# A change to a kernel

A Trainium2 kernel in raw Bass. Each change is traced through the code before it is run; then its result is given, and at the end why.

## The inputs

From the reference program:

~~~python
kernel_name = 'mk_adaln_ffn_d1_seqx_r8_f92179'
_drawn_inputs = setup_inputs
def setup_inputs(seed: int=0):
    np.random.seed(seed)
    _w = jnp.asarray
    def _rec_inputs():
        import jax
        import jax.numpy as jnp
        _rk = jax.random.key(seed)
        x = 7.22e-05 + 1 * jax.random.normal(jax.random.fold_in(_rk, 1), (16, 128, 256), jnp.float32)
        _lenS = 128 - jax.random.randint(jax.random.fold_in(_rk, 7), (16,), 0, max(1, 128 // 4) + 1, jnp.int32)
        _lenS2 = 128 - jax.random.randint(jax.random.fold_in(_rk, 8), (16,), 0, max(1, 128 // 4) + 1, jnp.int32)
        cond_2048 = jax.random.bernoulli(jax.random.fold_in(_rk, 11), 0.5063, (16, 256)).astype(jnp.float32)
        return (x, cond_2048)
    x, cond_2048 = _rec_inputs()
    def _L0_cond_setup():
        import jax, jax.numpy as jnp
        import numpy as np
        NH = 8
        NEG = -1e+30
        key = jax.random.key(seed)
        k1, k2, k3, k4 = jax.random.split(key, 4)
        B, D, T = (4, 128, 256)
        x = jax.random.normal(k1, (B, D, T), dtype=jnp.float32)
        mask = jax.random.randint(k2, (B, T), 0, 2).astype(jnp.float32)
        lim = float(np.sqrt(6.0 / (D + D)))
        Wq = jax.random.uniform(k3, (D, D), dtype=jnp.float32, minval=-lim, maxval=lim)
        Wo = jax.random.uniform(k4, (D, D), dtype=jnp.float32, minval=-lim, maxval=lim)
        return {'x': x, 'mask': mask, 'Wq': Wq, 'Wo': Wo}
    _L0_cond_all = _L0_cond_setup()
    _L0_cond_in = {k: v for k, v in _L0_cond_all.items() if k in ('Wq', 'Wo')}
    del _L0_cond_all
    def _L0_ffn_setup():
        import jax, jax.numpy as jnp
        import numpy as np
        B, S, H, I, E = (2, 256, 256, 176, 8)
        TOP_K = 2
        key = jax.random.key(seed)
        k0, k1, k2, k3, k4 = jax.random.split(key, 5)
        scale = float(np.sqrt(2.0 / (H + I)))
        return {'hidden_states': jax.random.normal(k0, (B, S, H), dtype=jnp.float32), 'router_w': jax.random.normal(k1, (E, H), dtype=jnp.float32) * H ** (-0.5), 'gate_w': jax.random.normal(k2, (E, I, H), dtype=jnp.float32) * scale, 'up_w': jax.random.normal(k3, (E, I, H), dtype=jnp.float32) * scale, 'down_w': jax.random.normal(k4, (E, H, I), dtype=jnp.float32) * scale}
    _L0_ffn_all = _L0_ffn_setup()
    _L0_ffn_in = {k: v for k, v in _L0_ffn_all.items() if k in ('router_w', 'gate_w', 'up_w', 'down_w')}
    del _L0_ffn_all
    return {'x': x, 'cond_2048': cond_2048, 'L0_cond_Wq': _L0_cond_in['Wq'], 'L0_cond_Wo': _L0_cond_in['Wo'], 'L0_ffn_router_w': _L0_ffn_in['router_w'], 'L0_ffn_gate_w': _L0_ffn_in['gate_w'], 'L0_ffn_up_w': _L0_ffn_in['up_w'], 'L0_ffn_down_w': _L0_ffn_in['down_w']}
def setup_inputs(seed=0):
    import zlib
    import numpy as np
    out = dict(_drawn_inputs(seed))
    spreads = {}
    factors = {}
    for name, (base, spread) in spreads.items():
        noise = np.random.default_rng([zlib.crc32(name.encode()), seed]).standard_normal(out[name].shape)
        drawn = base * np.exp(spread * noise) if base else spread * noise
        out[name] = jnp.asarray(drawn.astype(out[name].dtype))
    for name, factor in factors.items():
        out[name] = (out[name] * factor).astype(out[name].dtype)
    return out
~~~

## The kernel

This version passes the check below. Parts that the changes do not touch are left out, as marked.

~~~python
from contextlib import ExitStack
import concourse.bass as bass
from concourse import mybir
F32 = mybir.dt.float32
BF16 = mybir.dt.bfloat16
I32 = mybir.dt.int32
U32 = mybir.dt.uint32
ALU = mybir.AluOpType
ACT = mybir.ActivationFunctionType
AX = mybir.AxisListType
P = 128
NEG = -1e30
NH = 8
DK = P // NH
RING = 3
SRING = 6
LEFT = [0, 1, 2, 0, 1, 0]
RIGHT = [0, 0, 0, 1, 1, 2]
LEFT_RUNS = [(0, 0, 3), (3, 0, 2), (5, 0, 1)]
RIGHT_RUNS = [(0, 0, 1), (1, 0, 1), (2, 0, 2), (4, 1, 2)]
ROW_MASK = len(LEFT) * DK
ROW_MAX = ROW_MASK + 1
ROWS1 = ROW_MASK + 1
ROWS2 = ROW_MAX + 2
STACK_DMAS = len(LEFT_RUNS) + len(RIGHT_RUNS) + 1
def adaln_ffn(nc, x, cond, wqT, woT, routerT, guT, dnT, out):
    B, D, T = x.shape
    E = routerT.shape[1]
    I2 = guT.shape[2]
    I = I2 // 2
    IR = I - P
    NT = T // P
    V1 = DK + 1
    TOK = B * D
    SLOT_TILES = TOK // P + E - 1
    NS = SLOT_TILES
    assert D == P and NT == 2 and B == 16
    ctx = ExitStack()
    with ctx:
        def sb(name, shape, dt=F32):
            return ctx.enter_context(nc.sbuf_tensor(name, shape, dt))
        def sem(name):
            return ctx.enter_context(nc.semaphore(name))
        def sems(name, n):
            return [sem(f"{name}{i}") for i in range(n)]
        bank = [ctx.enter_context(nc.psum_tensor(f"bank{i}", [P, 512], F32)) for i in range(8)]
        parts_dram = [nc.dram_tensor(f"parts_dram{r}", [2, 3, DK, NH, T], BF16, kind="Internal").ap() for r in range(RING)]
        mask_dram = nc.dram_tensor("mask_dram", [B, 2, NH, T], BF16, kind="Internal").ap()
        rows_dram = nc.dram_tensor("rows_dram", [TOK, 2 * T], F32, kind="Internal").ap()
        ident = sb("ident", [P, P])
        ident_b = sb("ident_b", [P, P], BF16)
        before = sb("before", [P, P], BF16)
# ... lines 53 to 68 left out
        mask2 = sb("mask2", [B, 2, T], BF16)
        cond_all = sb("cond_all", [P, B, T])
        x_sb = sb("x_sb", [P, B, T])
        q_sb = sb("q_sb", [P, RING, T])
        rest = sb("rest", [P, T])
        parts = sb("parts", [P, RING, 2, 3, T], BF16)
        stack = [sb(f"stack{r}", [P, 2, NH, T], BF16) for r in range(RING)]
        v_sb = sb("v_sb", [P, RING, NT, NH, V1])
        row_max = sb("row_max", [P, 2, NT, NH // 2])
        neg_max = sb("neg_max", [P, 2, NT, 2, NH // 2], BF16)
        neg_rows = sb("neg_rows", [NH, 2, T], BF16)
        probs = sb("probs", [P, 2, NT, T])
        rsum = sb("rsum", [P, NT, NH])
        ctx_sb = sb("ctx_sb", [P, NT, P])
        ctxT = sb("ctxT", [P, T])
        h_sb = sb("h_sb", [P, RING, T])
# ... lines 85 to 90 left out
        first = sb("first", [P, B])
# ... lines 92 to 127 left out
        y_sb = [sb(f"y_sb{r}", [P, T]) for r in range(SRING)]
        consts_made = sem("consts_made")
        iotas_made = sem("iotas_made")
        cond_in = sem("cond_in")
        cond_all_in = sem("cond_all_in")
        weights_in = sem("weights_in")
        router_in = sem("router_in")
        experts_in = sem("experts_in")
        x_first_in = sem("x_first_in")
        x_rest_in = sem("x_rest_in")
        bias_made = sem("bias_made")
        mask_out = sem("mask_out")
# ... lines 140 to 144 left out
        parts_out = sems("parts_out", RING)
        stack_in = sems("stack_in", RING)
        vt_done = sem("vt_done")
        vt_copied = sem("vt_copied")
# ... lines 149 to 154 left out
        max_in = sems("max_in", 2)
        s2_done = sem("s2_done")
        exp_done = sem("exp_done")
        pv_done = sem("pv_done")
        recip_done = sem("recip_done")
        norm_done = sem("norm_done")
        ctxT_done = sem("ctxT_done")
        ctxT_copied = sem("ctxT_copied")
# ... lines 163 to 168 left out
        lg_copied = sem("lg_copied")
# ... lines 170 to 192 left out
            def __init__(self, c, j, n, items, peeled):
                self.c, self.j, self.n, self.items, self.peeled = c, j, n, items, peeled
            def has(self, d):
                return not self.peeled or 0 <= self.c + d < self.items
            def first(self, d, k):
                return self.peeled and self.c + d < k
            def at(self, d, times=1, plus=0):
                if self.peeled:
                    return times * (self.c + d) + plus
                return self.j * (self.n * times) + (times * (self.c + d) + plus)
            def slot(self, d):
                return (self.c + d) % self.n
            def use(self, d, times=1, plus=0):
                k = times * ((self.c + d) // self.n) + plus
                return k if self.peeled else self.j * times + k
        def run_steps(eng, step, n, items, first, loops, last):
            for c in range(first):
                step(Step(c, 0, n, items, True))
            with eng.Fori(0, loops) as j:
                for u in range(n):
                    step(Step(first + u, j, n, items, False))
            for c in range(first + n * loops, last):
                step(Step(c, 0, n, items, True))
        def attention_steps(eng, step):
            run_steps(eng, step, RING, B, 2, 4, B + 2)
        def expert_steps(eng, step):
            run_steps(eng, step, SRING, NS, 4, 3, NS + 3)
        block = ctx.enter_context(nc.Block())
        @block.gpsimd
        def _(pool):
            g = nc.gpsimd
            n_waits = [0]
            def wait_step(semaphore, value):
                pool.wait_ge(semaphore, value)
                if not isinstance(value, int):
                    n_waits[0] += 1
                    g.tensor_tensor(idle[:, n_waits[0]:n_waits[0] + 1], one_e[0:1, 0:1], one_e[0:1, 0:1], ALU.add)
            g.memset(ident[:, :], 0.0).then_inc(consts_made, 1)
            g.memset(before[:, :], 1.0).then_inc(consts_made, 1)
            g.memset(ones_b[:, :], 1.0).then_inc(consts_made, 1)
            pool.wait_ge(consts_made, 3)
            g.affine_select(out=ident[:, :], in_=ident[:, :], compare_op=ALU.not_equal, fill=1.0, base=0,
                            pattern=[[-1, P]], channel_multiplier=1).then_inc(consts_made, 1)
            g.affine_select(out=before[:, :], in_=before[:, :], compare_op=ALU.is_gt, fill=0.0, base=0,
                            pattern=[[1, P]], channel_multiplier=-1).then_inc(consts_made, 1)
            pool.wait_ge(consts_made, 5)
            g.tensor_copy(ident_b[:, :], ident[:, :]).then_inc(consts_made, 1)
            pool.wait_ge(consts_made, 6)
            for k in range(RING):
                g.memset(stack[k][ROW_MASK:P, :, :, :], 1.0).then_inc(consts_made, 1)
            pool.wait_ge(consts_made, 6 + RING)
            g.memset(v_sb[:, :, :, :, :], 1.0).then_inc(consts_made, 1)
            g.memset(one_e[:, :], 1.0).then_inc(consts_made, 1)
            pool.wait_ge(consts_made, 11)
            pool.wait_ge(cond_all_in, 16)
            def make_parts(st, d):
                k, pt = st.slot(d), parts[:, st.slot(d)]
                wait_step(q_copied, st.at(d, 1, 1))
                if not st.first(d, RING):
                    wait_step(parts_out[k], st.use(d, 96))
                g.tensor_copy(pt[:, 0, 0, :], q_sb[:, k, :]).then_inc(parts_step, 1)
                wait_step(parts_step, st.at(d, 3, 1))
                g.tensor_tensor(rest[:, :], q_sb[:, k, :], pt[:, 0, 0, :], ALU.subtract).then_inc(parts_step, 1)
                wait_step(parts_step, st.at(d, 3, 2))
                g.tensor_copy(pt[:, 0, 1, :], rest[:, :]).then_inc(parts_step, 1)
                wait_step(parts_step, st.at(d, 3, 3))
                g.tensor_tensor(pt[:, 0, 2, :], rest[:, :], pt[:, 0, 1, :], ALU.subtract).then_inc(parts_made, 1)
                wait_step(parts_made, st.at(d, 4, 1))
                b = st.at(d)
                mask = cond_all[:, bass.ds(b, 1), :].rearrange("p o t -> p (o t)")
                for p in range(3):
                    g.tensor_tensor(pt[:, 1, p, :], pt[:, 0, p, :], mask, ALU.mult).then_inc(parts_made, 1)
            make_parts(Step(0, 0, RING, B, True), 0)
            make_parts(Step(1, 0, RING, B, True), 0)
            def step(st):
                if st.has(2):
                    make_parts(st, 2)
            attention_steps(pool, step)
            def iota(ap, pattern, base=0, per_partition=0):
                g.iota(ap, pattern, base=base, channel_multiplier=per_partition,
                       allow_small_or_imprecise_dtypes=True).then_inc(iotas_made, 1)
# ... lines 274 to 285 left out
            def slot_step(st):
# ... lines 287 to 297 left out
                if st.has(0):
# ... lines 299 to 303 left out
                    g.indirect_dma_start(got[c][:, :], None, rows_dram[:, :],
                                         bass.IndirectOffsetOnAxis(ap=take[c][:, 0:1], axis=0)).then_inc(got_in[c], 16)
            run_steps(pool, slot_step, SRING, NS, SRING, 2, NS + SRING)
            for c in range(SRING):
                pool.wait_ge(y_out[c], 16 * len(range(c, NS, SRING)))
        @block.sync
        def _(sp):
            sp.dma_start(wq_sb[:, :], wqT).then_inc(weights_in, 16)
            sp.dma_start(x_sb[:, 0:2, :], x[0:2].rearrange("b d t -> d b t")).then_inc(x_first_in, 16)
            sp.dma_start(x_sb[:, 2:B, :], x[2:B].rearrange("b d t -> d b t")).then_inc(x_rest_in, 16)
            sp.dma_start(cond_sb[:, :], cond).then_inc(cond_in, 16)
            sp.dma_start(cond_all[:, :, :].rearrange("p b t -> p (b t)"),
                         cond.rearrange("(o b) t -> o (b t)", o=1).to_broadcast([P, B * T])).then_inc(cond_all_in, 16)
            sp.dma_start(wo_sb[:, :], woT).then_inc(weights_in, 16)
            sp.dma_start(rt_sb[:, :, :], routerT.rearrange("(k p) e -> p k e", p=P)).then_inc(router_in, 16)
            sp.wait_ge(bias_made, 2)
            for h in range(NH):
                sp.dma_start(mask_dram[:, :, h, :], mask2[:, :, :]).then_inc(mask_out, 16)
            def ready(st, *values):
                return values if st.peeled else [sp.snap(a) for a in values]
            def write_parts(st, d):
                k = st.slot(d)
                sp.wait_ge(parts_made, st.at(d, 4, 4))
                for side in range(2):
                    for p in range(3):
                        sp.dma_start(parts_dram[k][side, p].rearrange("k h t -> h k t"),
                                     parts[:, k, side, p, :]).then_inc(parts_out[k], 16)
            def read_stack(st, d):
                k = st.slot(d)
                b, = ready(st, st.at(d))
                if not st.first(d, RING):
                    sp.wait_ge(s2_done, st.at(d - RING, NH, NH))
                sp.dma_start(stack[k][ROW_MASK:ROW_MASK + 1, :, :, :],
                             mask_dram[bass.ds(b, 1), :, :, :]).then_inc(stack_in[k], 16)
                sp.wait_ge(parts_out[k], st.use(d, 96, 96))
                for side, runs in enumerate((LEFT_RUNS, RIGHT_RUNS)):
                    for row, p, n in runs:
                        sp.dma_start(stack[k][row * DK:(row + n) * DK, side, :, :],
                                     parts_dram[k][side, p:p + n].rearrange("p k h t -> (p k) h t")).then_inc(stack_in[k], 16)
            def write_max(st, d, half):
                sp.wait_ge(neg_copied, st.at(d, 2, half + 1))
                for p in range(2):
                    n = NH // 2
                    sp.dma_start(stack[st.slot(d)][ROW_MAX + p:ROW_MAX + p + 1, 1, half * n:half * n + n, :],
                                 neg_rows[p * n:p * n + n, half, :]).then_inc(max_in[half], 16)
            write_parts(Step(0, 0, RING, B, True), 0)
            sp.wait_ge(mask_out, 16 * NH)
            read_stack(Step(0, 0, RING, B, True), 0)
            write_parts(Step(1, 0, RING, B, True), 0)
            for k in range(NT):
                sp.dma_start(gu_sb[:, k, :, :], guT[:, k * P:(k + 1) * P, :].rearrange("e p i -> p e i")).then_inc(experts_in, 16)
            sp.dma_start(dn_sb[:, :, :], dnT[:, 0:P, :].rearrange("e i t -> i e t")).then_inc(experts_in, 16)
            sp.dma_start(dn2_sb[:, :, :], dnT[:, P:I, :].rearrange("e i t -> i e t")).then_inc(experts_in, 16)
            sp.dma_start(rows_dram[:, T:2 * T], x.rearrange("b d t -> (b d) t")).then_inc(x_out, 16)
            def step(st):
                if st.has(1):
                    read_stack(st, 1)
                if st.has(-1):
                    write_max(st, -1, 1)
                if st.has(2):
                    write_parts(st, 2)
                if st.has(-2):
                    t, copied = ready(st, st.at(-2, P), st.at(-2, 1, 1))
                    sp.wait_ge(h_copied, copied)
                    sp.dma_start(rows_dram[bass.ds(t, P), 0:T], h_sb[:, st.slot(-2), :]).then_inc(h_out[st.slot(-2)], 16)
                if st.has(0):
                    write_max(st, 0, 0)
            attention_steps(sp, step)
        @block.tensor
        def _(pe):
            t_ = nc.tensor
            def project_q(st, d):
                if st.first(d, 3):
                    pe.wait_ge(x_first_in if st.first(d, 2) else x_rest_in, 16)
                b = st.at(d)
                if not st.first(d, 1):
                    pe.wait_ge(q_copied, st.at(d))
                t_.matmul(bank[5][:, 0:T], wq_sb[:, :], x_sb[:, bass.ds(b, 1), :].rearrange("p o t -> p (o t)"), start=True, stop=True).then_inc(q_done, 1)
            def turn_values(st, d):
                pe.wait_ge(q_copied, st.at(d, 1, 1))
                if not st.first(d, 2):
                    pe.wait_ge(neg_copied, st.at(d - 2, 2, 2))
                elif not st.first(d, 1):
                    pe.wait_ge(vt_copied, 1)
                for k in range(NT):
                    mm = t_.transpose(bank[6][:, k * P:(k + 1) * P], q_sb[:, st.slot(d), k * P:(k + 1) * P], ident[:, :])
                mm.then_inc(vt_done, 1)
            def turn_max(st, d, half):
                pe.wait_ge(neg_made, st.at(d, 2, half + 1))
                last = d + (2 if half == 1 else 1)
                last = min(st.c + last, B) if st.peeled else st.at(last)
                pe.wait_ge(vt_copied, last if half == 1 else (min(st.c + d + 2, B) if st.peeled else st.at(d, 1, 2)))
                if half == 0 and not st.first(d, 1):
                    pe.wait_ge(neg_copied, st.at(d, 2))
                to = bank[6][:, :].bitcast(BF16)
                for q in range(NT):
                    mm = t_.transpose(to[0:NH, q * P:(q + 1) * P],
                                      neg_max[:, half, q, :, :].rearrange("p a h -> p (a h)"), ident_b[:, :])
                mm.then_inc(neg_turned, 1)
            def scores_for_max(st, h):
                k = st.slot(0)
                if h == 0:
                    pe.wait_ge(stack_in[k], st.use(0, 16 * STACK_DMAS, 16 * STACK_DMAS))
                if h >= 2 or not st.first(0, 1):
                    pe.wait_ge(max_done, st.at(0, NH, h - 1))
                for q in range(NT):
                    mm = t_.matmul(bank[h % 2][:, q * T:(q + 1) * T], stack[k][0:ROWS1, 1, h, q * P:(q + 1) * P],
                                   stack[k][0:ROWS1, 0, h, :], start=True, stop=True)
                mm.then_inc(s1_done, 1)
            def scores_for_exp(st, h):
                k = st.slot(-1)
                if h % 4 == 0:
                    pe.wait_ge(max_in[h // 4], st.at(-1, 32, 32))
                if h >= 2 or not st.first(-1, 1):
                    pe.wait_ge(exp_done, st.at(-1, NH, h - 1))
                for q in range(NT):
                    mm = t_.matmul(bank[2 + h % 2][:, q * T:(q + 1) * T], stack[k][0:ROWS2, 0, h, q * P:(q + 1) * P],
                                   stack[k][0:ROWS2, 1, h, :], start=True, stop=True)
                mm.then_inc(s2_done, 1)
            def apply_probs(st, h):
                pe.wait_ge(exp_done, st.at(-1, NH, h + 1))
                if h == 0:
                    if not st.first(-1, 1):
                        pe.wait_ge(norm_done, st.at(-1))
                    pe.wait_ge(vt_copied, st.at(-1, 1, 1))
                for q in range(NT):
                    for k in range(NT):
                        o = (q * NH + h) * V1
                        mm = t_.matmul(bank[4][:, o:o + V1], probs[:, h % 2, k, q * P:(q + 1) * P],
                                       v_sb[:, st.slot(-1), k, h, :], start=(k == 0), stop=(k == NT - 1))
                mm.then_inc(pv_done, 1)
            def turn_context(st):
                pe.wait_ge(norm_done, st.at(-2, 1, 1))
                if not st.first(-2, 1):
                    pe.wait_ge(lg_copied, st.at(-2))
                for k in range(NT):
                    mm = t_.transpose(bank[7][:, k * P:(k + 1) * P], ctx_sb[:, k, :], ident[:, :])
                mm.then_inc(ctxT_done, 1)
            def project_out(st):
                pe.wait_ge(ctxT_copied, st.at(-2, 1, 1))
                t_.matmul(bank[7][:, 0:T], wo_sb[:, :], ctxT[:, :], start=True, stop=True).then_inc(h_done, 1)
            def turn_hidden(st):
                pe.wait_ge(h_copied, st.at(-2, 1, 1))
                for k in range(NT):
                    mm = t_.transpose(bank[7][:, k * P:(k + 1) * P], h_sb[:, st.slot(-2), k * P:(k + 1) * P], ident[:, :])
                mm.then_inc(hT_done, 1)
            def router(st):
                pe.wait_ge(hT_copied, st.at(-2, 1, 1))
                for k in range(NT):
                    mm = t_.matmul(bank[7][:, 0:E], hT[:, k, :], rt_sb[:, k, :], start=(k == 0), stop=(k == NT - 1))
                mm.then_inc(lg_done, 1)
            pe.wait_ge(weights_in, 32)
            pe.wait_ge(router_in, 16)
            pe.wait_ge(consts_made, 10)
            s0 = Step(0, 0, RING, B, True)
            project_q(s0, 0)
            project_q(s0, 1)
            turn_values(s0, 0)
            def step(st):
                if st.has(2):
                    project_q(st, 2)
                if st.has(-1):
                    turn_max(st, -1, 1)
                for h in range(NH):
                    if h == 1 and st.has(-2):
                        turn_context(st)
                    if h == 2 and st.has(1):
                        turn_values(st, 1)
                    if h == 3 and st.has(-2):
                        project_out(st)
                    if h == 5 and st.has(-2):
                        turn_hidden(st)
                    if h == 6 and st.has(0):
                        turn_max(st, 0, 0)
                    if h == 7 and st.has(-2):
                        router(st)
                    if st.has(0):
                        scores_for_max(st, h)
                    if st.has(-1):
                        scores_for_exp(st, h)
                        if h >= 1:
                            apply_probs(st, h - 1)
                if st.has(-1):
                    apply_probs(st, NH - 1)
            attention_steps(pe, step)
            pe.wait_ge(onehot_made, 1)
            hot = onehot_b[:, :, :].rearrange("p b e -> p (b e)")
# ... lines 491 to 493 left out
            for b in range(B):
                mm = t_.matmul(bank[1][:, 0:E], ones_b[:, :], onehot_b[:, b, :], start=(b == 0), stop=(b == B - 1))
            mm.then_inc(ranks_done, 1)
            pe.wait_ge(cols_made, 1)
            for b in range(B):
# ... lines 499 to 503 left out
            def expert_of(st, d):
                m = st.at(d)
                return pe.value_load(expert_i[0:1, bass.ds(m, 1)], min_val=0, max_val=E - 1)
# ... lines 507 to 546 left out
        def _(act):
            a = nc.scalar
            def copy_q(st, d):
                pe_b = bank[5][:, 0:T]
                act.wait_ge(q_done, st.at(d, 1, 1))
                if not st.first(d, RING):
                    act.wait_ge(parts_made, st.at(d - RING, 4, 4))
                    act.wait_ge(vt_done, st.at(d - RING, 1, 1))
                a.copy(q_sb[:, st.slot(d), :], pe_b).then_inc(q_copied, 1)
            def exponential(st, h):
                act.wait_ge(s2_done, st.at(-1, NH, h + 1))
                if h >= 2 or not st.first(-1, 1):
                    act.wait_ge(pv_done, st.at(-1, NH, h - 1))
                a.activation(probs[:, h % 2, :, :].rearrange("p k t -> p (k t)"), bank[2 + h % 2][:, 0:NT * T], ACT.Exp,
                             scale=float(DK) ** -0.5).then_inc(exp_done, 1)
            s0 = Step(0, 0, RING, B, True)
            copy_q(s0, 0)
            copy_q(s0, 1)
            def step(st):
                for h in range(NH):
                    if st.has(-1):
                        exponential(st, h)
                    if h == 0 and st.has(2):
                        copy_q(st, 2)
                    if h == 1 and st.has(-2):
                        act.wait_ge(ctxT_done, st.at(-2, 1, 1))
                        a.copy(ctxT[:, :], bank[7][:, 0:T]).then_inc(ctxT_copied, 1)
                    if h == 3 and st.has(-2):
                        act.wait_ge(h_done, st.at(-2, 1, 1))
                        if not st.first(-2, RING):
                            act.wait_ge(h_out[st.slot(-2)], st.use(-2, 16))
                        a.copy(h_sb[:, st.slot(-2), :], bank[7][:, 0:T]).then_inc(h_copied, 1)
                    if h == 5 and st.has(-2):
                        act.wait_ge(hT_done, st.at(-2, 1, 1))
                        a.copy(hT[:, :, :].rearrange("p k d -> p (k d)"), bank[7][:, 0:T]).then_inc(hT_copied, 1)
                    if h == 7 and st.has(-2):
                        act.wait_ge(lg_done, st.at(-2, 1, 1))
                        b = st.at(-2)
                        a.copy(logits[:, bass.ds(b, 1), :].rearrange("p a e -> p (a e)"), bank[7][:, 0:E]).then_inc(lg_copied, 1)
            attention_steps(act, step)
            act.wait_ge(gap_made, 1)
            a.activation(gate[:, :], gap[:, :], ACT.Exp).then_inc(gap_exp, 1)
            def slot_step(st):
# ... lines 590 to 600 left out
                if st.has(-2):
# ... lines 602 to 605 left out
                    a.copy(actT[:, m2, 0, :], bank[3][:, 0:P])
                    a.copy(actT[0:IR, m2, 1, :], bank[3][0:IR, P:2 * P]).then_inc(a_copied, 1)
            expert_steps(act, slot_step)
        @block.vector
        def _(dve):
            v = nc.vector
            dve.wait_ge(cond_in, 16)
            v.tensor_scalar(mask2[:, 0, :], cond_sb[:, :], -NEG, NEG, ALU.mult, ALU.add).then_inc(bias_made, 1)
            v.tensor_copy(mask2[:, 1, :], cond_sb[:, :]).then_inc(bias_made, 1)
            dve.wait_ge(consts_made, 10)
            def copy_values(st, d):
                dve.wait_ge(vt_done, st.at(d, 1, 1))
                v.tensor_copy(v_sb[:, st.slot(d), :, :, 0:DK],
                              bank[6][:, 0:T].rearrange("p (k h c) -> p k h c", k=NT, h=NH)).then_inc(vt_copied, 1)
            def copy_max(st, d, half):
                dve.wait_ge(neg_turned, st.at(d, 2, half + 1))
                if not st.first(d, 1):
                    dve.wait_ge(max_in[half], st.at(d, 32))
                v.tensor_copy(neg_rows[:, half, :], bank[6][:, :].bitcast(BF16)[0:NH, 0:T]).then_inc(neg_copied, 1)
            def negate_max(st, half):
                dve.wait_ge(max_done, st.at(0, NH, 4 * half + 4))
                v.tensor_scalar(neg_max[:, half, :, 0, :], row_max[:, half, :, :], -1.0, None, ALU.mult).then_inc(neg_hi_made, 1)
                dve.wait_ge(neg_hi_made, st.at(0, 2, half + 1))
                v.scalar_tensor_tensor(out=neg_max[:, half, :, 1, :], in0=row_max[:, half, :, :], scalar=-1.0,
                                       in1=neg_max[:, half, :, 0, :], op0=ALU.mult, op1=ALU.subtract).then_inc(neg_made, 1)
            copy_values(Step(0, 0, RING, B, True), 0)
            def step(st):
                if st.has(-2):
                    dve.wait_ge(pv_done, st.at(-2, NH, NH))
                    pv = bank[4][:, 0:NT * NH * V1].rearrange("p (k h c) -> p k h c", k=NT, h=NH)
                    v.reciprocal(rsum[:, :, :], pv[:, :, :, DK]).then_inc(recip_done, 1)
                    dve.wait_ge(recip_done, st.at(-2, 1, 1))
                    if not st.first(-2, 1):
                        dve.wait_ge(ctxT_done, st.at(-2))
                    v.tensor_tensor(ctx_sb[:, :, :].rearrange("p k (h c) -> p (k h) c", h=NH),
                                    bank[4][:, 0:NT * NH * V1].rearrange("p (g c) -> p g c", c=V1)[:, :, 0:DK],
                                    rsum[:, :, :].rearrange("p k (h o) -> p (k h) o", o=1).to_broadcast([P, NT * NH, DK]), ALU.mult).then_inc(norm_done, 1)
                if st.has(-1):
                    copy_max(st, -1, 1)
                for h in range(NH):
                    if st.has(0):
                        dve.wait_ge(s1_done, st.at(0, NH, h + 1))
                        v.tensor_reduce(row_max[:, h // 4, :, h % 4:h % 4 + 1],
                                        bank[h % 2][:, 0:NT * T].rearrange("p (q k) -> p q k", q=NT), AX.X, ALU.max).then_inc(max_done, 1)
                    if h == 2 and st.has(1):
                        copy_values(st, 1)
                    if h == 3 and st.has(0):
                        negate_max(st, 0)
                    if h == 6 and st.has(0):
                        copy_max(st, 0, 0)
                if st.has(0):
                    negate_max(st, 1)
            attention_steps(dve, step)
            steps = [0]
            def then(ins):
                steps[0] += 1
                ins.then_inc(route_step, 1)
                dve.wait_ge(route_step, steps[0])
# ... lines 664 to 702 left out
            def per_token(ap):
                return ap.rearrange("p (b o) -> p b o", o=1).to_broadcast([P, B, NS])
# ... lines 705 to 724 left out
            def slot_step(st):
# ... lines 726 to 733 left out
                if st.has(-3):
                    m2, c = (st.c - 3) % 2, st.slot(-3)
                    dve.wait_ge(dn_done, st.at(-3, 1, 1))
                    if not st.first(-3, SRING):
                        dve.wait_ge(y_out[c], st.use(-3, 16))
                    v.tensor_tensor(y_sb[c][:, :], bank[4 + m2][:, 0:T], got[c][:, T:2 * T], ALU.add).then_inc(y_done, 1)
            expert_steps(dve, slot_step)
def kernel(x, cond_2048, L0_cond_Wq, L0_cond_Wo, L0_ffn_router_w, L0_ffn_gate_w, L0_ffn_up_w, L0_ffn_down_w):
    import numpy as np
    import concourse.bacc as bacc
    from concourse import mybir as mb
    from concourse.bass_utils import run_bass_kernel_spmd as run
    data = {
        "x": x, "cond": cond_2048, "wqT": L0_cond_Wq.T, "woT": L0_cond_Wo.T, "routerT": L0_ffn_router_w.T,
        "guT": np.concatenate([L0_ffn_gate_w.transpose(0, 2, 1), L0_ffn_up_w.transpose(0, 2, 1)], axis=2),
        "dnT": L0_ffn_down_w.transpose(0, 2, 1),
    }
    nc = bacc.Bacc("TRN2", target_bir_lowering=False, num_devices=1)
    arrays, args = {}, []
    for name, a in data.items():
        a = np.ascontiguousarray(a)
        arrays[f"in_{name}"] = a
        args.append(nc.dram_tensor(f"in_{name}", a.shape, mb.dt.from_np(a.dtype), kind="ExternalInput").ap())
    args.append(nc.dram_tensor("out_0", x.shape, mb.dt.from_np(x.dtype), kind="ExternalOutput").ap())
# ... lines 758 to 761 left out
~~~

## The check

Each version is built for the chip and then run in the instruction-level simulator with its race detector on. The run must end, and the outputs must be finite and agree with the reference within bounds. A version can fail by a data race, a semaphore race, a deadlock, NaN or inf, wrong values, a read of memory that it has not written, or a refusal by the build. The simulator fills memory that was never written with NaN and refuses most reads of bytes that still belong to an earlier tile. The race detector takes semaphore waits and drains, with what follows from them, as order. Queue order serves between TensorE's matmuls and transposes, except in the row-tile case below; on another engine it does not order a compute instruction's write after an earlier compute instruction's read, whatever the distance. It also counts as data races, when nothing orders them, two engines on one PSUM bank and 32-partition quadrant, reads included; two matmuls from different row tiles of one tiling mode into one bank and quadrant; and two Pool instructions in which different Q7 cores both read or both write the same 16 partitions, the cores being counted from each operand's start partition. A wait on an engine's compute instruction covers its earlier compute instructions. Most reads of SBUF or PSUM bytes last written under another tensor's name are refused, padding included.

## Change 1, to the kernel above

~~~diff
--- before.py
+++ after.py
@@ -1,4 +1,5 @@
 from contextlib import ExitStack
+import numpy as np
 import concourse.bass as bass
 from concourse import mybir
 F32 = mybir.dt.float32
@@ -17,7 +18,7 @@
 LEFT = [0, 1, 2, 0, 1, 0]
 RIGHT = [0, 0, 0, 1, 1, 2]
 LEFT_RUNS = [(0, 0, 3), (3, 0, 2), (5, 0, 1)]
-RIGHT_RUNS = [(0, 0, 1), (1, 0, 1), (2, 0, 2), (4, 1, 2)]
+RIGHT_RUNS = [(0, 0, -3), (3, 1, -2), (5, 2, 1)]
 ROW_MASK = len(LEFT) * DK
 ROW_MAX = ROW_MASK + 1
 ROWS1 = ROW_MASK + 1
@@ -30,7 +31,8 @@
     I = I2 // 2
     IR = I - P
     NT = T // P
-    V1 = DK + 1
+    VC = 2 * DK
+    HG = P // VC
     TOK = B * D
     SLOT_TILES = TOK // P + E - 1
     NS = SLOT_TILES
@@ -44,7 +46,7 @@
         def sems(name, n):
             return [sem(f"{name}{i}") for i in range(n)]
         bank = [ctx.enter_context(nc.psum_tensor(f"bank{i}", [P, 512], F32)) for i in range(8)]
-        parts_dram = [nc.dram_tensor(f"parts_dram{r}", [2, 3, DK, NH, T], BF16, kind="Internal").ap() for r in range(RING)]
+        parts_dram = [nc.dram_tensor(f"parts_dram{r}", [2, 3, P, T], BF16, kind="Internal").ap() for r in range(RING)]
         mask_dram = nc.dram_tensor("mask_dram", [B, 2, NH, T], BF16, kind="Internal").ap()
         rows_dram = nc.dram_tensor("rows_dram", [TOK, 2 * T], F32, kind="Internal").ap()
         ident = sb("ident", [P, P])
@@ -73,12 +75,13 @@
         rest = sb("rest", [P, T])
         parts = sb("parts", [P, RING, 2, 3, T], BF16)
         stack = [sb(f"stack{r}", [P, 2, NH, T], BF16) for r in range(RING)]
-        v_sb = sb("v_sb", [P, RING, NT, NH, V1])
+        v_sb = sb("v_sb", [P, RING, NT, NH, VC])
         row_max = sb("row_max", [P, 2, NT, NH // 2])
         neg_max = sb("neg_max", [P, 2, NT, 2, NH // 2], BF16)
         neg_rows = sb("neg_rows", [NH, 2, T], BF16)
-        probs = sb("probs", [P, 2, NT, T])
-        rsum = sb("rsum", [P, NT, NH])
+        probs = sb("probs", [P, NH, NT, T])
+        pv_sb = sb("pv_sb", [P, NH // HG, T])
+        rsum = sb("rsum", [P, NT * NH])
         ctx_sb = sb("ctx_sb", [P, NT, P])
         ctxT = sb("ctxT", [P, T])
         h_sb = sb("h_sb", [P, RING, T])
@@ -128,6 +131,7 @@
         y_sb = [sb(f"y_sb{r}", [P, T]) for r in range(SRING)]
         consts_made = sem("consts_made")
         iotas_made = sem("iotas_made")
+        rows_made = sem("rows_made")
         cond_in = sem("cond_in")
         cond_all_in = sem("cond_all_in")
         weights_in = sem("weights_in")
@@ -156,6 +160,8 @@
         s2_done = sem("s2_done")
         exp_done = sem("exp_done")
         pv_done = sem("pv_done")
+        pv_copied = sem("pv_copied")
+        pvT_done = sem("pvT_done")
         recip_done = sem("recip_done")
         norm_done = sem("norm_done")
         ctxT_done = sem("ctxT_done")
@@ -237,19 +243,14 @@
                             pattern=[[1, P]], channel_multiplier=-1).then_inc(consts_made, 1)
             pool.wait_ge(consts_made, 5)
             g.tensor_copy(ident_b[:, :], ident[:, :]).then_inc(consts_made, 1)
-            pool.wait_ge(consts_made, 6)
-            for k in range(RING):
-                g.memset(stack[k][ROW_MASK:P, :, :, :], 1.0).then_inc(consts_made, 1)
-            pool.wait_ge(consts_made, 6 + RING)
-            g.memset(v_sb[:, :, :, :, :], 1.0).then_inc(consts_made, 1)
             g.memset(one_e[:, :], 1.0).then_inc(consts_made, 1)
-            pool.wait_ge(consts_made, 11)
-            pool.wait_ge(cond_all_in, 16)
+            pool.wait_ge(consts_made, 7)
+            pool.wait_ge(cond_all_in, 32)
             def make_parts(st, d):
                 k, pt = st.slot(d), parts[:, st.slot(d)]
                 wait_step(q_copied, st.at(d, 1, 1))
                 if not st.first(d, RING):
-                    wait_step(parts_out[k], st.use(d, 96))
+                    wait_step(parts_out[k], st.use(d, 16))
                 g.tensor_copy(pt[:, 0, 0, :], q_sb[:, k, :]).then_inc(parts_step, 1)
                 wait_step(parts_step, st.at(d, 3, 1))
                 g.tensor_tensor(rest[:, :], q_sb[:, k, :], pt[:, 0, 0, :], ALU.subtract).then_inc(parts_step, 1)
@@ -310,24 +311,27 @@
         def _(sp):
             sp.dma_start(wq_sb[:, :], wqT).then_inc(weights_in, 16)
             sp.dma_start(x_sb[:, 0:2, :], x[0:2].rearrange("b d t -> d b t")).then_inc(x_first_in, 16)
-            sp.dma_start(x_sb[:, 2:B, :], x[2:B].rearrange("b d t -> d b t")).then_inc(x_rest_in, 16)
             sp.dma_start(cond_sb[:, :], cond).then_inc(cond_in, 16)
-            sp.dma_start(cond_all[:, :, :].rearrange("p b t -> p (b t)"),
-                         cond.rearrange("(o b) t -> o (b t)", o=1).to_broadcast([P, B * T])).then_inc(cond_all_in, 16)
+            def load_cond(a, b):
+                sp.dma_start(cond_all[:, a:b, :].rearrange("p b t -> p (b t)"),
+                             cond[a:b, :].rearrange("(o b) t -> o (b t)", o=1).to_broadcast([P, (b - a) * T])).then_inc(cond_all_in, 16)
+            load_cond(0, 2)
+            sp.wait_ge(bias_made, 2)
+            for side in range(2):
+                sp.dma_start(mask_dram[:, side, :, :],
+                             mask2[:, side:side + 1, :].to_broadcast([B, NH, T])).then_inc(mask_out, 16)
+            load_cond(2, B)
+            sp.dma_start(x_sb[:, 2:4, :], x[2:4].rearrange("b d t -> d b t")).then_inc(x_rest_in, 16)
+            sp.dma_start(x_sb[:, 4:B, :], x[4:B].rearrange("b d t -> d b t")).then_inc(x_rest_in, 16)
             sp.dma_start(wo_sb[:, :], woT).then_inc(weights_in, 16)
             sp.dma_start(rt_sb[:, :, :], routerT.rearrange("(k p) e -> p k e", p=P)).then_inc(router_in, 16)
-            sp.wait_ge(bias_made, 2)
-            for h in range(NH):
-                sp.dma_start(mask_dram[:, :, h, :], mask2[:, :, :]).then_inc(mask_out, 16)
             def ready(st, *values):
                 return values if st.peeled else [sp.snap(a) for a in values]
             def write_parts(st, d):
                 k = st.slot(d)
                 sp.wait_ge(parts_made, st.at(d, 4, 4))
-                for side in range(2):
-                    for p in range(3):
-                        sp.dma_start(parts_dram[k][side, p].rearrange("k h t -> h k t"),
-                                     parts[:, k, side, p, :]).then_inc(parts_out[k], 16)
+                sp.dma_start(parts_dram[k].rearrange("s p r t -> r (s p) t"),
+                             parts[:, k, :, :, :].rearrange("r s p t -> r (s p) t")).then_inc(parts_out[k], 16)
             def read_stack(st, d):
                 k = st.slot(d)
                 b, = ready(st, st.at(d))
@@ -335,19 +339,24 @@
                     sp.wait_ge(s2_done, st.at(d - RING, NH, NH))
                 sp.dma_start(stack[k][ROW_MASK:ROW_MASK + 1, :, :, :],
                              mask_dram[bass.ds(b, 1), :, :, :]).then_inc(stack_in[k], 16)
-                sp.wait_ge(parts_out[k], st.use(d, 96, 96))
+                sp.wait_ge(parts_out[k], st.use(d, 16, 16))
                 for side, runs in enumerate((LEFT_RUNS, RIGHT_RUNS)):
                     for row, p, n in runs:
-                        sp.dma_start(stack[k][row * DK:(row + n) * DK, side, :, :],
-                                     parts_dram[k][side, p:p + n].rearrange("p k h t -> (p k) h t")).then_inc(stack_in[k], 16)
+                        src = parts_dram[k][side, p:p + max(n, 1)].rearrange("p (k h) t -> p k (h t)", h=NH)
+                        if n > 0:
+                            src = src.rearrange("p k w -> (p k) w")
+                        else:
+                            src = src.to_broadcast([-n, DK, NH * T])
+                        sp.dma_start(stack[k][row * DK:(row + abs(n)) * DK, side, :, :].rearrange("r h t -> r (h t)"),
+                                     src).then_inc(stack_in[k], 16)
             def write_max(st, d, half):
                 sp.wait_ge(neg_copied, st.at(d, 2, half + 1))
-                for p in range(2):
-                    n = NH // 2
-                    sp.dma_start(stack[st.slot(d)][ROW_MAX + p:ROW_MAX + p + 1, 1, half * n:half * n + n, :],
-                                 neg_rows[p * n:p * n + n, half, :]).then_inc(max_in[half], 16)
+                n = NH // 2
+                sp.dma_start(stack[st.slot(d)][ROW_MAX:ROW_MAX + 2, 1, half * n:half * n + n, :],
+                             neg_rows[:, half, :]).then_inc(max_in[half], 16)
             write_parts(Step(0, 0, RING, B, True), 0)
-            sp.wait_ge(mask_out, 16 * NH)
+            sp.wait_ge(mask_out, 32)
+            sp.wait_ge(rows_made, RING)
             read_stack(Step(0, 0, RING, B, True), 0)
             write_parts(Step(1, 0, RING, B, True), 0)
             for k in range(NT):
@@ -374,7 +383,7 @@
             t_ = nc.tensor
             def project_q(st, d):
                 if st.first(d, 3):
-                    pe.wait_ge(x_first_in if st.first(d, 2) else x_rest_in, 16)
+                    pe.wait_ge(*((x_first_in, 16) if st.first(d, 2) else (x_rest_in, 32)))
                 b = st.at(d)
                 if not st.first(d, 1):
                     pe.wait_ge(q_copied, st.at(d))
@@ -413,29 +422,35 @@
             def scores_for_exp(st, h):
                 k = st.slot(-1)
                 if h % 4 == 0:
-                    pe.wait_ge(max_in[h // 4], st.at(-1, 32, 32))
+                    pe.wait_ge(max_in[h // 4], st.at(-1, 16, 16))
                 if h >= 2 or not st.first(-1, 1):
                     pe.wait_ge(exp_done, st.at(-1, NH, h - 1))
                 for q in range(NT):
                     mm = t_.matmul(bank[2 + h % 2][:, q * T:(q + 1) * T], stack[k][0:ROWS2, 0, h, q * P:(q + 1) * P],
                                    stack[k][0:ROWS2, 1, h, :], start=True, stop=True)
                 mm.then_inc(s2_done, 1)
-            def apply_probs(st, h):
-                pe.wait_ge(exp_done, st.at(-1, NH, h + 1))
-                if h == 0:
-                    if not st.first(-1, 1):
-                        pe.wait_ge(norm_done, st.at(-1))
-                    pe.wait_ge(vt_copied, st.at(-1, 1, 1))
+            def apply_probs(st, d, g):
+                pe.wait_ge(exp_done, st.at(d, NH, HG * (g + 1)))
+                if g == 0:
+                    if not st.first(d, 1):
+                        pe.wait_ge(pv_copied, st.at(d))
+                    pe.wait_ge(vt_copied, st.at(d, 1, 1))
+                for k in range(NT):
+                    for c in range(HG):
+                        mm = t_.matmul(bank[4][c * VC:(c + 1) * VC, g * T:(g + 1) * T], v_sb[:, st.slot(d), k, HG * g + c, :],
+                                       probs[:, HG * g + c, k, :], start=(k == 0), stop=(k == NT - 1))
+                mm.then_inc(pv_done, 1)
+            def turn_products(st):
+                pe.wait_ge(pv_copied, st.at(-2, 1, 1))
+                if not st.first(-2, 1):
+                    pe.wait_ge(lg_copied, st.at(-2))
                 for q in range(NT):
-                    for k in range(NT):
-                        o = (q * NH + h) * V1
-                        mm = t_.matmul(bank[4][:, o:o + V1], probs[:, h % 2, k, q * P:(q + 1) * P],
-                                       v_sb[:, st.slot(-1), k, h, :], start=(k == 0), stop=(k == NT - 1))
-                mm.then_inc(pv_done, 1)
+                    for g in range(NH // HG):
+                        mm = t_.transpose(bank[7][:, (q * NT + g) * P:(q * NT + g + 1) * P],
+                                          pv_sb[:, g, q * P:(q + 1) * P], ident[:, :])
+                mm.then_inc(pvT_done, 1)
             def turn_context(st):
                 pe.wait_ge(norm_done, st.at(-2, 1, 1))
-                if not st.first(-2, 1):
-                    pe.wait_ge(lg_copied, st.at(-2))
                 for k in range(NT):
                     mm = t_.transpose(bank[7][:, k * P:(k + 1) * P], ctx_sb[:, k, :], ident[:, :])
                 mm.then_inc(ctxT_done, 1)
@@ -454,7 +469,7 @@
                 mm.then_inc(lg_done, 1)
             pe.wait_ge(weights_in, 32)
             pe.wait_ge(router_in, 16)
-            pe.wait_ge(consts_made, 10)
+            pe.wait_ge(consts_made, 7)
             s0 = Step(0, 0, RING, B, True)
             project_q(s0, 0)
             project_q(s0, 1)
@@ -465,13 +480,15 @@
                 if st.has(-1):
                     turn_max(st, -1, 1)
                 for h in range(NH):
-                    if h == 1 and st.has(-2):
+                    if h == 2 and st.has(-2):
+                        turn_products(st)
+                    if h == 3 and st.has(1):
+                        turn_values(st, 1)
+                    if h == 4 and st.has(-2):
                         turn_context(st)
-                    if h == 2 and st.has(1):
-                        turn_values(st, 1)
-                    if h == 3 and st.has(-2):
+                    if h == 5 and st.has(-2):
                         project_out(st)
-                    if h == 5 and st.has(-2):
+                    if h == 6 and st.has(-2):
                         turn_hidden(st)
                     if h == 6 and st.has(0):
                         turn_max(st, 0, 0)
@@ -481,10 +498,10 @@
                         scores_for_max(st, h)
                     if st.has(-1):
                         scores_for_exp(st, h)
-                        if h >= 1:
-                            apply_probs(st, h - 1)
-                if st.has(-1):
-                    apply_probs(st, NH - 1)
+                    if h == 0 and st.has(-2):
+                        apply_probs(st, -2, 1)
+                    if h == 4 and st.has(-1):
+                        apply_probs(st, -1, 0)
             attention_steps(pe, step)
             pe.wait_ge(onehot_made, 1)
             hot = onehot_b[:, :, :].rearrange("p b e -> p (b e)")
@@ -555,9 +572,9 @@
                 a.copy(q_sb[:, st.slot(d), :], pe_b).then_inc(q_copied, 1)
             def exponential(st, h):
                 act.wait_ge(s2_done, st.at(-1, NH, h + 1))
-                if h >= 2 or not st.first(-1, 1):
-                    act.wait_ge(pv_done, st.at(-1, NH, h - 1))
-                a.activation(probs[:, h % 2, :, :].rearrange("p k t -> p (k t)"), bank[2 + h % 2][:, 0:NT * T], ACT.Exp,
+                if h % HG == 0 and not st.first(-1, 1):
+                    act.wait_ge(pv_done, st.at(-1, 2, h // HG - 1))
+                a.activation(probs[:, h, :, :].rearrange("p k t -> p (k t)"), bank[2 + h % 2][:, 0:NT * T], ACT.Exp,
                              scale=float(DK) ** -0.5).then_inc(exp_done, 1)
             s0 = Step(0, 0, RING, B, True)
             copy_q(s0, 0)
@@ -566,17 +583,22 @@
                 for h in range(NH):
                     if st.has(-1):
                         exponential(st, h)
-                    if h == 0 and st.has(2):
+                    if h == 0 and st.has(-2):
+                        act.wait_ge(pv_done, st.at(-2, 2, 2))
+                        if not st.first(-2, 1):
+                            act.wait_ge(pvT_done, st.at(-2))
+                        a.copy(pv_sb[:, :, :].rearrange("p g t -> p (g t)"), bank[4][:, :]).then_inc(pv_copied, 1)
+                    if h == 1 and st.has(2):
                         copy_q(st, 2)
-                    if h == 1 and st.has(-2):
+                    if h == 4 and st.has(-2):
                         act.wait_ge(ctxT_done, st.at(-2, 1, 1))
                         a.copy(ctxT[:, :], bank[7][:, 0:T]).then_inc(ctxT_copied, 1)
-                    if h == 3 and st.has(-2):
+                    if h == 5 and st.has(-2):
                         act.wait_ge(h_done, st.at(-2, 1, 1))
                         if not st.first(-2, RING):
                             act.wait_ge(h_out[st.slot(-2)], st.use(-2, 16))
                         a.copy(h_sb[:, st.slot(-2), :], bank[7][:, 0:T]).then_inc(h_copied, 1)
-                    if h == 5 and st.has(-2):
+                    if h == 6 and st.has(-2):
                         act.wait_ge(hT_done, st.at(-2, 1, 1))
                         a.copy(hT[:, :, :].rearrange("p k d -> p (k d)"), bank[7][:, 0:T]).then_inc(hT_copied, 1)
                     if h == 7 and st.has(-2):
@@ -612,15 +634,21 @@
             dve.wait_ge(cond_in, 16)
             v.tensor_scalar(mask2[:, 0, :], cond_sb[:, :], -NEG, NEG, ALU.mult, ALU.add).then_inc(bias_made, 1)
             v.tensor_copy(mask2[:, 1, :], cond_sb[:, :]).then_inc(bias_made, 1)
-            dve.wait_ge(consts_made, 10)
+            ones_pair = float(np.frombuffer(np.array([0x3F803F80], np.uint32).tobytes(), np.float32)[0])
+            for k in range(RING):
+                v.memset(stack[k][ROW_MASK:P, 0, :, :].rearrange("p h t -> p (h t)").bitcast(F32), ones_pair).then_inc(rows_made, 1)
+            v.memset(v_sb[:, :, :, :, :], 0.0).then_inc(rows_made, 1)
+            dve.wait_ge(rows_made, RING + 1)
+            v.memset(v_sb[:, :, :, :, DK:DK + 1], 1.0).then_inc(rows_made, 1)
+            dve.wait_ge(rows_made, RING + 2)
             def copy_values(st, d):
                 dve.wait_ge(vt_done, st.at(d, 1, 1))
                 v.tensor_copy(v_sb[:, st.slot(d), :, :, 0:DK],
-                              bank[6][:, 0:T].rearrange("p (k h c) -> p k h c", k=NT, h=NH)).then_inc(vt_copied, 1)
+                              bank[6][:, 0:T].rearrange("p (k c h) -> p k h c", k=NT, h=NH)).then_inc(vt_copied, 1)
             def copy_max(st, d, half):
                 dve.wait_ge(neg_turned, st.at(d, 2, half + 1))
                 if not st.first(d, 1):
-                    dve.wait_ge(max_in[half], st.at(d, 32))
+                    dve.wait_ge(max_in[half], st.at(d, 16))
                 v.tensor_copy(neg_rows[:, half, :], bank[6][:, :].bitcast(BF16)[0:NH, 0:T]).then_inc(neg_copied, 1)
             def negate_max(st, half):
                 dve.wait_ge(max_done, st.at(0, NH, 4 * half + 4))
@@ -629,25 +657,25 @@
                 v.scalar_tensor_tensor(out=neg_max[:, half, :, 1, :], in0=row_max[:, half, :, :], scalar=-1.0,
                                        in1=neg_max[:, half, :, 0, :], op0=ALU.mult, op1=ALU.subtract).then_inc(neg_made, 1)
             copy_values(Step(0, 0, RING, B, True), 0)
+            def normalize(st):
+                dve.wait_ge(pvT_done, st.at(-2, 1, 1))
+                pv = bank[7][:, :].rearrange("p (g c) -> p g c", c=VC)
+                v.reciprocal(rsum[:, :], pv[:, :, DK]).then_inc(recip_done, 1)
+                dve.wait_ge(recip_done, st.at(-2, 1, 1))
+                v.tensor_tensor(ctx_sb[:, :, :].rearrange("p k (h c) -> p (k h) c", h=NH), pv[:, :, 0:DK],
+                                rsum[:, :].rearrange("p (g o) -> p g o", o=1).to_broadcast([P, NT * NH, DK]),
+                                ALU.mult).then_inc(norm_done, 1)
             def step(st):
-                if st.has(-2):
-                    dve.wait_ge(pv_done, st.at(-2, NH, NH))
-                    pv = bank[4][:, 0:NT * NH * V1].rearrange("p (k h c) -> p k h c", k=NT, h=NH)
-                    v.reciprocal(rsum[:, :, :], pv[:, :, :, DK]).then_inc(recip_done, 1)
-                    dve.wait_ge(recip_done, st.at(-2, 1, 1))
-                    if not st.first(-2, 1):
-                        dve.wait_ge(ctxT_done, st.at(-2))
-                    v.tensor_tensor(ctx_sb[:, :, :].rearrange("p k (h c) -> p (k h) c", h=NH),
-                                    bank[4][:, 0:NT * NH * V1].rearrange("p (g c) -> p g c", c=V1)[:, :, 0:DK],
-                                    rsum[:, :, :].rearrange("p k (h o) -> p (k h) o", o=1).to_broadcast([P, NT * NH, DK]), ALU.mult).then_inc(norm_done, 1)
-                if st.has(-1):
-                    copy_max(st, -1, 1)
                 for h in range(NH):
                     if st.has(0):
                         dve.wait_ge(s1_done, st.at(0, NH, h + 1))
                         v.tensor_reduce(row_max[:, h // 4, :, h % 4:h % 4 + 1],
                                         bank[h % 2][:, 0:NT * T].rearrange("p (q k) -> p q k", q=NT), AX.X, ALU.max).then_inc(max_done, 1)
-                    if h == 2 and st.has(1):
+                    if h == 0 and st.has(-1):
+                        copy_max(st, -1, 1)
+                    if h == 2 and st.has(-2):
+                        normalize(st)
+                    if h == 3 and st.has(1):
                         copy_values(st, 1)
                     if h == 3 and st.has(0):
                         negate_max(st, 0)
@@ -743,8 +771,10 @@
     import concourse.bacc as bacc
     from concourse import mybir as mb
     from concourse.bass_utils import run_bass_kernel_spmd as run
+    dk = L0_cond_Wq.shape[0] // NH
+    wqT = np.asarray(L0_cond_Wq).reshape(NH, dk, -1).transpose(2, 1, 0).reshape(-1, NH * dk)
     data = {
-        "x": x, "cond": cond_2048, "wqT": L0_cond_Wq.T, "woT": L0_cond_Wo.T, "routerT": L0_ffn_router_w.T,
+        "x": x, "cond": cond_2048, "wqT": wqT, "woT": L0_cond_Wo.T, "routerT": L0_ffn_router_w.T,
         "guT": np.concatenate([L0_ffn_gate_w.transpose(0, 2, 1), L0_ffn_up_w.transpose(0, 2, 1)], axis=2),
         "dnT": L0_ffn_down_w.transpose(0, 2, 1),
     }
~~~

### Trace

1. Hunks in order.
 - `RIGHT_RUNS` takes negative counts. `V1` becomes `VC`=32 and `HG`=4.
 - `parts_dram` becomes [2,3,128,256]. `v_sb`, `probs` and `rsum` are reshaped, and `pv_sb` is new. New semaphores: `rows_made`, `pv_copied`, `pvT_done`.
 - Pool loses the `stack` and `v_sb` memsets, and the `consts_made` and `cond_all_in` targets change.
 - SP: loads are split or reordered, `mask_dram` takes two broadcast DMAs, and `write_parts` and `write_max` take one DMA each.
 - PE: `apply_probs` is turned around and uses column tiles in bank 4. `turn_products` goes to bank 7, and the positions in h change.
 - ACT: the `exponential` waits change, a bank 4 copy is added, and positions move.
 - DVE: memsets, the `copy_values` order, `normalize` on bank 7, and a later `copy_max`.
 - Host: `wqT` columns are permuted.

2. Row permutation. `reshape(NH, dk, -1).transpose(2, 1, 0)` makes q row r = c*8+h. `"p (k h) t -> p k (h t)"` puts component k on a stack row with h along the free axis, as before. `copy_values` reads bank 6 as `(k c h)` into `k h c`, so V columns are per head. `ctx_sb` is still `(h c)`, which matches `woT`. The layouts agree.

3. Runs. `RIGHT` = [0,0,0,1,1,2]; (0,0,-3), (3,1,-2), (5,2,1) give three copies of part 0, two of part 1 and one of part 2. `STACK_DMAS` recomputes to 3+3+1 = 7, and `read_stack` issues the mask DMA plus six, so 112 per use. Destination [48,2048] against source [3,16,2048] differs only in shape; the old code already paired [8,16,256] with [128,256]. The SBUF side keeps its partitions in dim 0. `write_max` sends 8 rows of 256 into 2 rows of 4x256, row p*4+h to (p,h), which is the right order.

4. Counts. `consts_made`: 3 memsets, 2 selects, `ident_b`, `one_e` = 7, matching both waits. `cond_all_in` 32, `x_rest_in` 32 and `mask_out` 32 each match two DMAs. `parts_out` is 16 per use, with waits `st.use(d, 16)` and `(16,16)`. `max_in` is 16 per batch with `st.at(-1, 16, 16)`, and the next increment lies behind `copy_max`, which waits `max_in`. Startup: SP waits `bias_made`, which needs only `cond_in`, issued earlier. Nothing waits in a circle there.

5. Does a stack row go unwritten now that side 1 is not memset? Side 0 rows 96..127 get 0x3F803F80, two bf16 ones per word. Row 96 of both sides comes from `mask_dram`; side 1 rows 97 and 98 come from `write_max` before `scores_for_exp`, behind `max_in[h // 4]`. `scores_for_max` stops at row 96. SP waits `rows_made` 3 before the mask-row DMA, and `stack_in` carries the order to PE. `v_sb` zeros, the one column and the value copies are separated by the waits at 4 and 5. No unwritten byte is read.

6. Bank 4. Each matmul writes 32 partitions at 32c, columns g*256..+255. The Trainium skill's PSUM page has `first_mm` clear bits for the bank within the written quadrants only, so interleaving c inside k does not disturb another quadrant. Could g=1 clear g=0? It clears bits after both g=0 terms have landed in issue order; the data stays. The TensorE page allows output starts 0/32/64/96 as column tiles, and all have full K, so there is one row tile. All 512 columns are written before ACT's copy, which waits `pv_done` 2(c-2)+2. The next g=0 waits `pv_copied` c-1, set at step c, h=0. No overlap.

7. `v_sb` lifetime: g=1 of batch c-2 now runs in step c, while `copy_values` for batch c+1 writes slot (c+1)%3 = (c-2)%3. At c=5, batch 6 takes slot 0, which batch 3 is still using at h=0. Is that a race? `copy_values` waits `vt_done` 7, incremented by `turn_values` at PE h==3, after `apply_probs(st, -2, 1)` at h==0. That wait covers the earlier PE reads.

8. `probs`: with b=c-1, `exponential` h=0 waits `pv_done` 2b-1 (g=0 of b-1) and h=4 waits 2b (g=1 of b-1). For b=4 these are 7 and 8. Value 8 comes at PE step 5 h==0, which needs only exponentials of step 4. Heads 1..3 and 5..7 follow those waits, so every overwritten head has been consumed.

9. Bank 7 and `pv_sb`. `turn_products` waits `pv_copied` and `lg_copied` c-2. Column (q*2+g)*128 + 32c + v gives group q*8+h, which is what `normalize` divides; column 16 of each group is the sum, nonzero. `turn_context` overwrites bank 7 only after `norm_done`. The ACT rewrite of `pv_sb` waits `pvT_done` c-2. The old `ctxT_done` wait for `ctx_sb` is gone; `pvT_done` of the current batch follows the earlier `turn_context` on PE, so its read is covered. `rsum` is ordered through `norm_done`, `turn_context`, and the next `pvT_done`.

10. Does delaying `copy_max(st, -1, 1)` break bank 6 or `row_max`? Reduction h=0 writes only half 0, whose last read is behind the earlier half-0 `neg_turned` wait. Half 1 is rewritten at h=4, after `copy_max` waited `neg_turned`. `turn_values` at PE h==3 waits `neg_copied` 2c, produced after reduction 0. Both orders hold.

11. Deadlock walk, step c=5. PE h=0: scores, then g=1 of 3. ACT: exp 0, bank 4 copy, exp 1, `copy_q`. PE h=2: transposes, scores. DVE: reduction 2, `normalize`. PE h=3: `turn_values`, scores; DVE reduction 3, copy, negate. PE h=4: `turn_context`; ACT exp 4, `ctxT`. PE h=5 `project_out`, ACT `h_sb`; h=6 `turn_hidden`, `hT`; h=7 router, logits. Each producer precedes its consumer. Batch 0 enters at unpeeled c=2 with waits of value 0. At c=17 only the -2 work remains: g=1 of batch 15 at h==0, ending cleanly.

12. Space grows by 12288+2880+2048 bytes, with the total partly left out; the printed large buffers leave ample room. In the expert phase bank 4 follows PE's last `pv_copied` wait. The expert lines are largely left out, yet no removed name shows in the printed ones.

13. Weighing: no fault is met on the printed lines. The riskiest access is the late read of `v_sb` in `apply_probs(st, -2, 1)`, closed by `dve.wait_ge(vt_done, st.at(d, 1, 1))` with `turn_values` placed at h==3. The residue is builder acceptance of the new DMA shapes. The forecast is a pass.

Verdict before the run: it passes the check (chance of passing: 82 in 100).

### Result

The version passed the check.

## Why change 1 passed

A near version failed with a data race:

~~~text
RaceCondition: Single-core race (core 0)
WRITE(stack0) without proper synchronization with prior op WRITE(stack0) which is DVE instruction #3, but this WRITE is only synchronized with DVE instructions through #2. The current op is SDMA packets on HWDGE queue of SP (qSPDynamicHW) engines 0 (#12 on engine 0).
Prior Instruction I-2854 : DVE Memset out=[dt.float32@stack0_set+196608:[[2048, 32], [1, 1024]]] mode=Const constant=1065369472  update:S[rows_made]++1
[cut]
~~~

From that version to this one:

~~~diff
--- before.py
+++ after.py
@@ -357,4 +357,5 @@
             write_parts(Step(0, 0, RING, B, True), 0)
             sp.wait_ge(mask_out, 32)
+            sp.wait_ge(rows_made, RING)
             read_stack(Step(0, 0, RING, B, True), 0)
             write_parts(Step(1, 0, RING, B, True), 0)
~~~

The easiest place to break was the initial fill of `stack`. The change takes that fill from Pool and gives rows 96 to 127 of side 0 to DVE: `v.memset(stack[k][ROW_MASK:P, 0, :, :]...)`. The mask-row DMA in `read_stack` then writes row 96, both sides, so the two writes overlap in row 96.

For `stack0`, which the message names, and for `stack1`, only `sp.wait_ge(rows_made, RING)` orders them. DVE's first two instructions raise `bias_made`; its third, fourth and fifth are the three memsets. Without the line, SP knows DVE only through `sp.wait_ge(bias_made, 2)`, and its `parts_made` wait leads to Pool, ACT and PE, not to a memset. The message says the same: prior DVE instruction #3, synchronized through #2. It prints the memset (start 196608 = 96 x 2048, 1024 words, `rows_made`) but not the DMA's access; row 96 makes it likely the mask-row DMA, since the part runs fill rows 0 to 95. The two versions differ in that one line.

In the kernel before the change, Pool's memsets preceded its `parts_made` instructions and its own `consts_made` waits, so SP's wait on `parts_made` covered them. The deciding rule comes from the message and the check: two writes to the same bytes, other than by TensorE's matmuls and transposes, need an order through semaphore waits or drains, with what follows from them. How often a chip would lose the row is not run.

The trace in hindsight. Step 5 decided the case: "SP waits `rows_made` 3 before the mask-row DMA", with RING = 3 and one increment per memset. Step 13 ranked the late `v_sb` read as the riskiest access instead; that read is indeed closed by `vt_done`, but the near run failed at the line of step 5. The pass settles the doubt in step 13 over builder acceptance of the new DMA shapes, and that the left-out expert lines, on which step 12 partly rested, use no removed name in a way the build refuses.

To carry over. When an initial fill moves to another engine, list every later writer of the same rows and find the wait that reaches the fill itself: a wait on an earlier instruction of that engine, here `bias_made`, does not cover it.
